# A change to a kernel

A Trainium2 kernel in raw Bass. Each change is traced through the code before it is run; then its result is given, and at the end why.

## The inputs

From the reference program:

~~~python
kernel_name = 'mk_adaln_d2_jaxref_r8_3ee3b4'
~~~

The reference program's inputs, by name, type and shape:

~~~text
L0_attn_x: float32 [1, 2048, 256]
L0_attn_Wq: float32 [256, 256]
L0_attn_bq: float32 [256]
L0_attn_Wk: float32 [256, 256]
L0_attn_bk: float32 [256]
L0_attn_Wv: float32 [256, 256]
L0_attn_bv: float32 [256]
L0_ffn_router_w: float32 [8, 256]
L0_ffn_gate_w: float32 [8, 256, 176]
L0_ffn_up_w: float32 [8, 256, 176]
L0_ffn_down_w: float32 [8, 176, 256]
L0_ffn_s_gate_w: float32 [256, 352]
L0_ffn_s_gate_b: float32 [352]
L0_ffn_s_up_w: float32 [256, 352]
L0_ffn_s_up_b: float32 [352]
L0_ffn_s_down_w: float32 [352, 256]
L0_ffn_s_down_b: float32 [256]
L0_c: float32 [1, 256]
L0_wmod: float32 [256, 1536]
L1_attn_A_l: float32 [32, 32]
L1_attn_r_l: float32 [1]
L1_attn_B_l: float32 [32, 32]
L1_attn_C_l: float32 [32, 32]
L1_ffn_weight: float32 [256, 256]
L1_ffn_bias: float32 [256]
L1_c: float32 [1, 256]
L1_wmod: float32 [256, 1536]
~~~

## The kernel

This version passes the check below. Parts that the changes do not touch are left out, as marked.

~~~python
from contextlib import ExitStack
import concourse.bass as bass
import numpy as np
from concourse import mybir
F32 = mybir.dt.float32
BF16 = mybir.dt.bfloat16
F32R = mybir.dt.float32r
I32, U32 = mybir.dt.int32, mybir.dt.uint32
ALU = mybir.AluOpType
ACT = mybir.ActivationFunctionType
AX = mybir.AxisListType
P = 128
T, D = 2048, 256
KT = D // P
NT = T // P
CH = 512
NC = T // CH
TPC = CH // P
H, DH = 16, 16
G = 4
NG = H // G
NU = NC * NG
MT = T // P
HALF = 64
BLK = 3
KR = BLK * DH
NM = 2
Q_PART = (0, 0, 1)
K_PART = (0, 1, 0)
HP = H // 2
GP = G // 2
LOADS = 2 * BLK
SLOTS = 6
VW = 32
E, I, SI = 8, 176, 352
# ... lines 36 to 38 left out
S_ROWS = [min(P, SI - P * s) for s in range(ST)]
DX = 32
PARTS = ((0, NT - TPC), (NT - TPC, TPC))
# ... lines 42 to 48 left out
GU_PIECES = ((0, 2), (2, 4), (4, 6), (6, E))
EPS = 1e-5
LEAD = 5
# ... lines 52 to 58 left out
AHEAD = 4
BEFORE = FILL.index(("i", 10))
MI = G * TPC
# ... lines 62 to 67 stand in the diff
    base = -(-nc.sbuf_base // 64) * 64
    top = [base]
    def region(nbytes):
# ... lines 71 to 76 left out
    def new(name, shape, dt=F32):
        n = int(np.prod(shape[1:])) * (2 if dt == BF16 else 4)
        return at(name, shape, dt, region(n))
    with ctx:
        x = new("x", [P, NT, D])
        early = region(E * GW * 4)
        hT_reg, wv_reg, wq_reg = early, early + KT * T * 4, early + KT * T * 4 + (KT + 1) * D * 4
        ident = new("ident", [P, P])
# ... lines 85 to 87 left out
        rows0 = new("rows0", [P, 6, D])
        GCA, GSA, GA, GB, MCB, MSB = range(6)
        mcol = [new(f"mcol{n}", [P, 12]) for n in range(2)]
        mv0, rs0 = new("mv0", [P, NT, 2]), new("rs0", [P, NT])
        mv1, rs1 = new("mv1", [P, TPC, 2]), new("rs1", [P, TPC])
        bn_st = new("bn_st", [P, TPC, 6])
        veps = new("veps", [P, TPC])
        m05 = new("m05", [P, TPC])
        c_col = [new(f"c_col{n}", [P, KT]) for n in range(2)]
        c_sil = [new(f"c_sil{n}", [P, KT]) for n in range(2)]
        bq_col, bk_col = new("bq_col", [P, KT]), new("bk_col", [P, KT])
# ... lines 99 to 105 stand in the diff
        AT_sb, BT_sb, CT_sb = new("AT_sb", [DX, DX]), new("BT_sb", [DX, DX]), new("CT_sb", [DX, DX])
        r_col = new("r_col", [P, 1])
        k_reg = region(H * T * 2)
        q_reg = region(4 * G * CH * 2)
        qp_reg = region(KT * 3 * T * 2)
        p_reg = region(2 * G * CH * 4)
        e_reg = region(8192)
        v_reg = region(MT * H * VW * 4)
        hT = at("hT", [P, KT, T], F32, hT_reg)
        kst = at("kst", [P, HP, T], F32R, k_reg)
        qst = at("qst", [P, 4, GP, CH], F32R, q_reg)
        q32 = at("q32", [P, 2, CH], F32, q_reg + 8192)
        parts = at("parts", [P, SLOTS, 2, CH], F32R, qp_reg)
        prob = at("prob", [P, 2, G, CH], F32, p_reg)
        o_x = at("o_x", [P, MI, VW], F32, e_reg)
        att_t = at("att_t", [P, TPC, G, DH], F32, e_reg + 2048)
        ga_q = at("ga_q", [P, NG, DH], F32, e_reg + 3072)
# ... lines 123 to 157 left out
        before_bf, ones_bf = little("before_bf", [P, P], BF16), little("ones_bf", [P, P], BF16)
# ... lines 159 to 161 left out
        chosen = little("chosen", [P, NT, E], BF16)
# ... lines 163 to 176 left out
        for n, (home, (_, tiles)) in enumerate(zip((v2, v3 + 6144), PARTS)):
            small = [home]
            sorts.append(dict(
                over=little(f"over{n}", [P, E, tiles]), tiles_of=little(f"tiles_of{n}", [P, E]),
                earlier=little(f"earlier{n}", [P, E, E]), first=little(f"first{n}", [P, E]),
                place=little(f"place{n}", [P, tiles, E]), own=little(f"own{n}", [P, tiles, E]),
# ... lines 183 to 216 left out
        ps = ctx.enter_context(nc.psum_tensor("ps", [P, 8, CH], F32))
# ... lines 218 to 236 left out
        mx_ps, mx_read, nmx_s = sem("mx_ps"), sem("mx_read"), sem("nmx_s")
        nmT_s, nm_step, nm_s = sem("nmT_s"), sem("nm_step"), sem("nm_s")
        sc_ps, p_s, pv_s, o_s = sem("sc_ps"), sem("p_s"), sem("pv_s"), sem("o_s")
        rec_s, att_step, att_in, att_s = sem("rec_s"), sem("att_step"), sem("att_in"), sem("att_s")
# ... lines 241 to 244 left out
        tables_s, zero_s, zero_in = sem("tables_s"), sem("zero_s"), sem("zero_in")
        h_hi_s, h_full_s, h_lo_s, htm_s = sem("h_hi_s"), sem("h_full_s"), sem("h_lo_s"), sem("htm_s")
        lg_ps, rt, lg_s, exp_s, chosen_s = sem("lg_ps"), sem("rt"), sem("lg_s"), sem("exp_s"), sem("chosen_s")
        sort_ps, slot_s, owner_s = sem("sort_ps"), sem("slot_s"), sem("owner_s")
        placed = [sem(f"placed{n}") for n in range(len(PARTS))]
# ... lines 250 to 282 left out
            return n, slice(P * (i - TILES[0] * n), P * (i - TILES[0] * n + 1))
        def gather_of(d, j, k):
# ... lines 285 to 290 stand in the diff
        def two(ap):
            return ap.rearrange("p (j d) -> p j d", j=2)
        @block.sync
        def _(sp):
# ... lines 295 to 303 left out
            sp.dma_start(bv_row[:], bv.unsqueeze(0).to_broadcast([P, D])).then_inc(wv_in, 16)
            for dst, src in ((c_col[1][:], c1.rearrange("o (k p) -> p (o k)", p=P)),
                             (rw[:], routerT.rearrange("(k p) e -> p k e", p=P)),
                             (AT_sb[:], AT), (BT_sb[:], BT), (CT_sb[:], CT), (r_col[:], r_l.unsqueeze(0).to_broadcast([P, 1]))):
                sp.dma_start(dst, src, allow_slow_non_contiguous=True).then_inc(small_in, 16)
            sp.wait_ge(bias0, 1)
            for b_sb, b in ((bg, sg_b), (bu, su_b)):
                sp.dma_start(b_sb[:, 0:ST - 1], b[0:(ST - 1) * P].rearrange("(t p) -> p t", p=P),
                             allow_slow_non_contiguous=True).then_inc(small_in, 16)
                sp.dma_start(b_sb[0:S_ROWS[-1], ST - 1:ST], b[(ST - 1) * P:SI].unsqueeze(1)).then_inc(small_in, 16)
# ... lines 314 to 327 left out
            def load_q(g, c):
                for b in range(2):
                    for r in range(BLK):
                        row = HALF * b + DH * r
                        sp.dma_start(qst[row:row + DH, g, :, :].bitcast(F32),
                                     qd[Q_PART[r]].rearrange("(h b d) n -> b d h n", b=2, d=DH)[b][
                                         :, GP * g:GP * (g + 1), bass.ts(c, CH)]).then_inc(q_in, 16)
            def store_max(slot, halves=range(2)):
                for b in halves:
                    row = HALF * b + KR
                    rows = qst[row:row + NM, slot, :, :].bitcast(F32).rearrange("p k (j n) -> p (k j) n", j=TPC)
                    for q in range(NQ):
                        at_ = QD * q + MI * b
                        sp.dma_start(rows[:, :, QD * q:QD * (q + 1)], nmT[at_:at_ + MI, :]).then_inc(nm_in, 16)
# ... lines 342 to 362 left out
            def zero_slots(lo, hi):
                for n in range(len(TILES)):
                    a, b = max(lo - TILES[0] * n, 0), min(hi - TILES[0] * n, TILES[n])
                    if a < b:
                        sp.dma_start(x_slots[n].rearrange("(t p) d -> p t d", p=P)[:, a:b, :],
                                     zero[:].unsqueeze(1).to_broadcast([P, b - a, D])).then_inc(zero_in, 16)
# ... lines 369 to 414 left out
            for v in range(G, NU):
# ... lines 416 to 418 left out
                sp.wait_ge(sc_ps, G * MT * (v - NG + 1))
# ... lines 420 to 425 left out
                if v == G:
                    load_shared(ffw_in[0])
                    sp.wait_ge(vb_s, MT // 2)
# ... lines 429 to 431 left out
                if v == NU - 1:
                    sp.wait_ge(sc_ps, G * MT * (NU - NG + 1))
# ... lines 434 to 439 left out
            def load_tile(i):
                n, rows = tile_rows(i)
                sp.wait_ge(placed[n], 16 * 2 * PARTS[n][1])
# ... lines 443 to 446 left out
                sp.dma_start(xg[:, i % XB, :], x_slots[n][rows, :]).then_inc(xg_in[i % XB], 16)
            def store_tile(i):
                n, rows = tile_rows(i)
                sp.wait_ge(yv_s, i + 1)
                sp.dma_start(y_slots[n][rows, :], ysb[:, i % YB, :]).then_inc(y_out[i % YB], 16)
# ... lines 452 to 456 left out
            for i in range(TS + 2):
                if i >= 2:
                    store_tile(i - 2)
                if i + 6 < TS:
# ... lines 461 to 467 stand in the diff
                    sp.dma_start(sdb_row[:], sd_b.unsqueeze(0).to_broadcast([P, D])).then_inc(l1_in, 16)
                    sp.dma_start(b1_row[:], b1.unsqueeze(0).to_broadcast([P, D])).then_inc(l1_in, 16)
# ... lines 470 to 478 left out
        def _(pe):
            def mod_columns(n, wmod_n, bank, cols, done):
                for j in cols:
                    for k in range(KT):
                        last = nc.tensor.matmul(ps[:, bank, j:j + 1], wmod_n[:, k, P * j:P * (j + 1)],
                                                c_sil[n][:, k:k + 1], start=k == 0, stop=k == KT - 1)
                last.then_inc(done, 1)
# ... lines 486 to 514 left out
            def ring(entry, parts=range(2)):
                g = RING.index(entry)
                which, i = entry
                bank = 6 + g % 2
# ... lines 519 to 564 left out
            def maxima(g, i, p, n):
                if not isinstance(n, int) or n >= 2:
                    pe.wait_ge(mx_read, n - 1)
                a, j, m = i // (2 * TPC), i // 2 % TPC, 2 * (i % 2) + p
                for b in range(2):
                    rows = slice(HALF * b, HALF * b + KR)
# ... lines 571 to 577 stand in the diff
                    nxt = t + LEAD < MI
                    i = (t + LEAD) % MI
                    v, vg = (u + 1, (g + 1) % NG) if nxt else (u + 2, (g + 2) % NG)
                    if run and i == 0:
                        pe.wait_ge(q_in, (u + 3) * (16 * LOADS))
                        if first:
                            pe.wait_ge(kst_in[1], 32 * LOADS)
# ... lines 585 to 601 stand in the diff
                            maxima(vg, i, p, pairs + p)
                    def weigh_before():
                        if t == 0 and not first:
                            weigh((g - 1) % NG, MT - 1)
                        if t >= 1:
                            pe.wait_ge(p_s, u * (G * MT) + G * t)
                            if t == 1 and not first:
                                pe.wait_ge(o_s, u)
# ... lines 610 to 613 left out
                    if t in halved:
                        pe.wait_ge(p_s, u * (G * MT) + G * t)
                        weigh_half(g if t else (g - 1) % NG, (t - 1) % MT, 0)
# ... lines 617 to 619 left out
                    if t in halved:
                        weigh_half(g if t else (g - 1) % NG, (t - 1) % MT, 1).then_inc(pv_s, 1)
# ... lines 622 to 643 left out
            def first_maxima(i):
# ... lines 645 to 651 left out
                if i >= 2:
                    pe.wait_ge(mx_read, i - 1)
                for b in range(2):
                    rows = slice(HALF * b, HALF * b + KR)
                    last = nc.tensor.matmul(ps[:, 2 * p + b, :], qst[rows, 0, a, P * j:P * (j + 1)],
                                            kst[rows, a, CH * m:CH * (m + 1)], start=True, stop=True)
                last.then_inc(mx_ps, 1)
            for i in range(2 * MI):
# ... lines 660 to 663 left out
            for i in range(LEAD):
                for p in range(2):
                    maxima(1, i, p, 2 * MI + 2 * i + p)
# ... lines 667 to 669 left out
            pe.wait_ge(vb_s, MT // 2)
            pe.wait_ge(vconst, 1)
# ... lines 672 to 678 stand in the diff
                for j in range(TPC):
                    last = nc.tensor.transpose(ps[:, bank, P * j:P * (j + 1)], src[:, j, P * ft:P * (ft + 1)], ident[:])
                last.then_inc(tr_ps, 1)
            def turn1(c, ft):
                if c or ft:
                    pe.wait_ge(h_full_s, KT * c + ft)
# ... lines 685 to 696 stand in the diff
                        for a, b in ((hT_pair(0, k, c), rw_hi), (hT_pair(0, k, c), rw_lo), (hT_pair(1, k, c), rw_hi)):
# ... lines 698 to 721 stand in the diff
                rows = S_ROWS[s]
                m = 0
                for k in range(KT):
                    for wp, hp in PASSES:
                        last = nc.tensor.matmul(ps[0:rows, bank + n % 2, :], parts_[wp][:, k, P * s:P * s + rows],
# ... lines 727 to 729 left out
            def down(n):
                c, s = divmod(n, ST)
                rows = S_ROWS[s]
                if s == 0:
                    if c:
                        pe.wait_ge(y_read, c)
                    else:
                        pe.wait_ge(o_s, NU)
                for part, (a, b) in enumerate(((hid_hi, sd_hi), (hid_hi, sd_lo), (hid_lo, sd_hi))):
                    if part == 0:
                        pe.wait_ge(hid_hi_s, n + 1)
                    if part == 2:
                        pe.wait_ge(hid_lo_s, n + 1)
                    for j in range(TPC):
                        last = nc.tensor.matmul(ps[:, 6 + j // 2, D * (j % 2):D * (j % 2 + 1)],
                                                a[0:rows, n % 2, P * j:P * (j + 1)], b[0:rows, s, :],
                                                start=s == 0 and part == 0 and j % 2 == 0,
                                                stop=s == ST - 1 and part == 2, skip_group_check=True)
                last.then_inc(hid_used, 1)
# ... lines 749 to 762 stand in the diff
            pe.wait_ge(tables_s, 3)
            pe.wait_ge(h_full_s, KT * (NC - 1))
            hidden((sg_hi, sg_lo), 0, 0).then_inc(g_ps, 1)
# ... lines 766 to 783 stand in the diff
                if i:
                    pe.wait_ge(tl_s, i)
                for ft in range(KT):
                    last = nc.tensor.transpose(ps[:, 0, P * ft:P * (ft + 1)], xg[:, i % XB, P * ft:P * (ft + 1)], ident[:])
                last.then_inc(tin_ps, 1)
            for n in range(ST * NC):
# ... lines 790 to 801 stand in the diff
            turn_in(1)
            def gate_up(i, e):
# ... lines 804 to 815 left out
            def turn_hidden(i):
                pe.wait_ge(hdt_s, i + 1)
# ... lines 818 to 824 stand in the diff
            def down_tile(i, e):
                pe.wait_ge(hh_s, i + 1)
# ... lines 827 to 834 left out
                                                start=m == 0, stop=m == 5)
                        m += 1
# ... lines 837 to 842 stand in the diff
                if j == 2:
                    pe.wait_ge(row_s, 1)
# ... lines 845 to 853 left out
            def l1_turn(n, d):
                done = L1_ORDER.index((n, d))
                if done:
                    pe.wait_ge(hc_s, KT * done)
                for ft, bank in enumerate((1, 5)):
                    turn(ln(n, d), ft, bank, xhs[d % 2])
# ... lines 860 to 878 left out
            def l1_product(d, right, done, free):
                for half in range(2):
# ... lines 881 to 886 left out
                    last.then_inc(done, 1)
# ... lines 888 to 937 left out
            def end_product(m, h, right, done):
# ... lines 939 to 946 left out
                last.then_inc(done, 1)
# ... lines 948 to 973 left out
        def _(act):
# ... lines 975 to 1012 left out
            for entry in FILL:
# ... lines 1014 to 1019 left out
                if which == "v":
                    if n == 0:
                        act.wait_ge(vconst, 1)
                    nc.scalar.activation(vp[:, :, 2 * n:2 * n + 2, :, 0:DH],
                                         ps[:, 6 + g % 2, :].rearrange("p (j g k d) -> p g j k d", j=2, g=NG, k=G),
                                         ACT.Copy).then_inc(ring_read, 1)
                else:
                    nc.scalar.activation(mrow[:, 2 * n:2 * n + 2, :].rearrange("p a d -> p (a d)"), ps[:, 6 + g % 2, :],
                                         ACT.Copy).then_inc(ring_read, 1)
# ... lines 1029 to 1035 stand in the diff
                    for k in range(G):
# ... lines 1037 to 1049 stand in the diff
                                     gu_raw[:, lo:hi].rearrange("p e k n i -> p (e k n i)"), ACT.Copy).then_inc(gu_hi_s, 1)
            router_exp(2)
            act.wait_ge(ffw_in[1], 16 * 2 * KT)
            act.wait_ge(pv_s, MT * NU)
            for n in range(ST * NC):
                c, s = divmod(n, ST)
                rows = S_ROWS[s]
# ... lines 1057 to 1059 left out
                nc.scalar.activation(sig[0:rows, n % 2, :], ps[0:rows, n % 2, :], ACT.Silu,
                                     bias=bg[0:rows, s:s + 1]).then_inc(sig_s, 1)
# ... lines 1062 to 1064 left out
                nc.scalar.activation(hid_hi[0:rows, n % 2, :], hid[0:rows, n % 2, :], ACT.Copy).then_inc(hid_hi_s, 1)
# ... lines 1066 to 1098 left out
            def l1_modulate(n, d):
                col = 0 if n == 2 else 6
                act.wait_ge(mcol_ready, 3)
                for ft, bank in enumerate((1, 5)):
                    act.wait_ge(tr_ps, KT * ln(n, d) + ft + 1)
                    nc.scalar.activation(hTc[d % 2][:, ft, :], ps[:, bank, :], ACT.Identity,
                                         scale=mcol[1][:, col + 2 + ft:col + 3 + ft],
                                         bias=mcol[1][:, col + ft:col + 1 + ft]).then_inc(hc_s, 1)
# ... lines 1107 to 1126 left out
            def end_modulate(m, h):
                for ft in range(KT):
                    act.wait_ge(e_tr, 2 * m + h + 1)
                    col = 6 * m
                    nc.scalar.activation(hTe[:, ft, D * h:D * (h + 1)], ps[:, 4 * h, D * ft:D * (ft + 1)], ACT.Identity,
                                         scale=mcol[1][:, col + 2 + ft:col + 3 + ft],
                                         bias=mcol[1][:, col + ft:col + 1 + ft]).then_inc(e_hc, 1)
# ... lines 1134 to 1143 left out
        def _(dve):
            steps = [0]
            def then(ins):
                steps[0] += 1
                ins.then_inc(rows_step, 1)
                dve.wait_ge(rows_step, steps[0])
# ... lines 1150 to 1164 left out
            def normalise(n, c):
                q = ln(n, c)
                dve.wait_ge(rs_s, 2 * (q + 1))
                if n:
                    dve.wait_ge(tr_ps, KT * q)
                    if n == 1 and c:
                        dve.wait_ge(htm_s, 2 * c - 1)
                elif c >= 2:
                    dve.wait_ge(tr_ps, KT * (q - 1))
                for j in range(TPC):
                    t = TPC * c + j
                    mean, rs = (mv0[:, t, 0:1], rs0[:, t:t + 1]) if n == 0 else (mv1[:, j, 0:1], rs1[:, j:j + 1])
                    dst = xh[:, q % 2, j, :] if n == 0 else (xh1 if n == 1 else xhs[c % 2])[:, j, :]
                    nc.vector.tensor_scalar(dst, x_cols(t), mean, rs, ALU.subtract, ALU.mult).then_inc(xh_s, 1)
# ... lines 1179 to 1222 left out
            def reduce_pair(i, p, n):
# ... lines 1224 to 1226 left out
                nc.vector.tensor_reduce(own, ps[:, 2 * p:2 * p + 2, :], AX.X, ALU.max).then_inc(mx_read, 1)
            def negative_max(v):
                dve.wait_ge(mx_read, (v + 1) * (2 * MI))
                nc.vector.tensor_reduce(nmx[:, 0:MI], mxp[:], AX.X, ALU.max, negate=True).then_inc(nmx_s, 1)
# ... lines 1231 to 1236 left out
            def leave_output(u):
                dve.wait_ge(pv_s, (u + 1) * MT)
                if isinstance(u, int) and u == NU - 1:
                    dve.wait_ge(att_step, 2 * u)
# ... lines 1241 to 1249 stand in the diff
                    v = u + 1 if t + LEAD < MI else u + 2
                    run = (t + LEAD < MI and ahead >= 1) or (t + LEAD >= MI and ahead >= 2)
                    if t == 1 and not first:
                        leave_output(u - 1)
                    if run:
                        for p in range(2):
                            reduce_pair(i, p, v * (2 * MI) + 2 * i + p)
                            if i == 0 and p == 0:
                                turn_max(v - 1)
                    if t + LEAD == MI - 1 and ahead >= 1:
# ... lines 1260 to 1267 stand in the diff
                m, a, j, p = i // (2 * TPC), i // TPC % 2, i % TPC, i % 2
                dve.wait_ge(mx_ps, i + 1)
                own = mxp[:].rearrange("p (b i) m -> p b i m", b=2)[:, :, TPC * a + j, m]
                nc.vector.tensor_reduce(own, ps[:, 2 * p:2 * p + 2, :], AX.X, ALU.max).then_inc(mx_read, 1)
            for i in range(2 * MI):
                reduce_first(i)
            negative_max(0)
            for i in range(LEAD):
                for p in range(2):
                    reduce_pair(i, p, 2 * MI + 2 * i + p)
                    if i == 0 and p == 0:
                        turn_max(0)
            unit(0, True, 2)
            for u in range(1, NU - 2):
                unit(u, False, 2)
            def halves(c, ft, bank):
                i = KT * c + ft
                dve.wait_ge(tr_ps, KT * ln(1, c) + ft + 1)
                if i == 0:
                    dve.wait_ge(sc_ps, G * MT * (NU - 1))
                    dve.wait_ge(pv_s, MT * (NU - 2))
                if i >= 2:
                    dve.wait_ge(h_lo_s, i - 1)
# ... lines 1291 to 1295 left out
                nc.vector.tensor_scalar(h32[ft][:], ps[:, bank, :], scale, shift, ALU.mult, ALU.add).then_inc(h_full_s, 1)
# ... lines 1297 to 1301 left out
            def router_logits(c, bank, col):
                all_e = [P, TPC, E]
                logit = ps[:, bank, col:col + TPC * E].rearrange("p (t e) -> p t e", e=E)
                dve.wait_ge(lg_ps, c + 1)
                rt_then(nc.vector.tensor_reduce(r4[:], logit, AX.X, ALU.max))
                rt_then(nc.vector.tensor_copy(ce[:], logit))
                nc.vector.tensor_tensor(lg[:], ce[:], r4[:].unsqueeze(2).to_broadcast(all_e), ALU.subtract).then_inc(lg_s, 1)
            def router_ranks(c):
                all_e = [P, TPC, E]
                cmp_a, cmp_b = cmp1[c == NC - 1], cmp2[c == NC - 1]
                own_rank = rank[:, TPC * c:TPC * (c + 1), :]
                dve.wait_ge(exp_s, c + 1)
                rt_then(nc.vector.tensor_reduce(r4[:], pr[:], AX.X, ALU.add))
                rt_then(nc.vector.reciprocal(r4b[:], r4[:]))
                rt_then(nc.vector.tensor_tensor(pr[:], pr[:], r4b[:].unsqueeze(2).to_broadcast(all_e), ALU.mult))
                other = pr[:].unsqueeze(2).to_broadcast([P, TPC, E, E])
                own = pr[:].unsqueeze(3).to_broadcast([P, TPC, E, E])
                nc.vector.tensor_tensor(cmp_a[:], other, own, ALU.is_gt)
                rt_then(nc.vector.tensor_tensor(cmp_b[:], other, own, ALU.is_equal))
                rt_then(nc.vector.tensor_tensor(cmp_b[:], cmp_b[:], tri[:].unsqueeze(1).to_broadcast([P, TPC, E, E]), ALU.mult))
                rt_then(nc.vector.tensor_tensor(cmp_a[:], cmp_a[:], cmp_b[:], ALU.add))
                rt_then(nc.vector.tensor_reduce(own_rank, cmp_a[:], AX.X, ALU.add))
                nc.vector.tensor_scalar(chosen[:, TPC * c:TPC * (c + 1), :], own_rank, 2.0, None, ALU.is_lt).then_inc(chosen_s, 1)
            def router(c, bank, col):
                router_logits(c, bank, col)
                router_ranks(c)
            def shares(c):
# ... lines 1329 to 1333 left out
                rt_then(nc.vector.reciprocal(r4b[:], r4[:]))
                for k, top in enumerate((top0, top1)):
                    rt_then(nc.vector.tensor_tensor(share[:, TPC * c:TPC * (c + 1), k], top[:], r4b[:], ALU.mult))
            def sort(part):
# ... lines 1338 to 1345 stand in the diff
                                                       count[:, 0:tiles].unsqueeze(1).to_broadcast([P, E, tiles]),
                                                       ALU.mult, ALU.is_gt))
                rt_then(nc.vector.tensor_reduce(s["tiles_of"][:], s["over"][:], AX.X, ALU.add))
                rt_then(nc.vector.tensor_tensor(s["earlier"][:], s["tiles_of"][:].unsqueeze(1).to_broadcast([P, E, E]), tri[:],
                                                ALU.mult))
                rt_then(nc.vector.tensor_reduce(first[:], s["earlier"][:], AX.X, ALU.add))
                rt_then(nc.vector.scalar_tensor_tensor(s["place"][:], first[:].unsqueeze(1).to_broadcast([P, tiles, E]), float(P),
                                                       earlier_tokens, ALU.mult, ALU.add))
                for k in range(2):
                    rt_then(nc.vector.scalar_tensor_tensor(s["own"][:], own_rank, float(k), s["place"][:], ALU.is_equal, ALU.mult))
                    rt_then(nc.vector.tensor_reduce(s["slot"][:, :, k], s["own"][:], AX.X, ALU.add))
                nc.vector.tensor_copy(slots[:, t0:t0 + tiles, :], s["slot"][:]).then_inc(slot_s, 1)
                n = TILES[part]
                rt_then(nc.vector.tensor_tensor(s["begun"][:], count[0:1, 0:n].unsqueeze(2).to_broadcast([1, n, E]),
                                                first[0:1].unsqueeze(1).to_broadcast([1, n, E]), ALU.is_ge))
                rt_then(nc.vector.tensor_reduce(s["ends"][:], s["begun"][:], AX.X, ALU.add))
                nc.vector.tensor_scalar(owner[:, first_tile:first_tile + n], s["ends"][:], -1.0, None, ALU.add).then_inc(owner_s, 1)
# ... lines 1363 to 1367 left out
            def both_halves(c):
                for ft in range(KT):
                    halves(c, ft, 1)
            def beside_last_but_one(t):
                if t == 11:
                    begin_feed()
                if t == 12:
                    normalise(1, 0)
            unit(NU - 2, False, 1, beside=beside_last_but_one)
# ... lines 1377 to 1383 stand in the diff
            router(0, 2, 0)
            shares(0)
            normalise(1, 1)
            both_halves(1)
            statistics(1, 2)
            router(1, 2, 32)
            shares(1)
# ... lines 1391 to 1398 stand in the diff
                flat = "p e k n i -> p (e k n i)"
                nc.vector.tensor_tensor(gu_lo[:, lo:hi].rearrange(flat), gu_raw[:, lo:hi].rearrange(flat),
                                        gu_hi[:, lo:hi].bitcast(F32).rearrange(flat), ALU.subtract).then_inc(gu_lo_s, 1)
# ... lines 1402 to 1410 left out
            def beside_shared(n):
                if n == 1:
                    dve.wait_ge(pv_s, MT * (NU - 1))
                    sort(0)
# ... lines 1415 to 1417 left out
                if n == 3:
                    normalise(1, NC - 1)
# ... lines 1420 to 1424 left out
                if n == 7:
                    dve.wait_ge(pv_s, MT * NU)
                    router_logits(NC - 1, 5, 0)
                if n == 8:
# ... lines 1429 to 1436 stand in the diff
                dve.wait_ge(sig_s, n + 1)
                dve.wait_ge(u_ps, n + 1)
                if n >= 2:
                    dve.wait_ge(hid_lo_s, n - 1)
                full = hid[0:rows, n % 2, :]
                nc.vector.scalar_tensor_tensor(full, ps[0:rows, 2 + n % 2, :], bu[0:rows, s:s + 1], sig[0:rows, n % 2, :],
# ... lines 1443 to 1445 left out
                nc.vector.tensor_tensor(hid_lo[0:rows, n % 2, :], full, hid_hi[0:rows, n % 2, :].bitcast(F32),
# ... lines 1447 to 1492 left out
            def leave_bw():
                dve.wait_ge(bwT_ps, 1)
                nc.vector.tensor_tensor(bwT[:], ps[:, 1, :].rearrange("p (k o) -> p k o", k=KT),
                                        rows1[:, GB1, :].unsqueeze(1).to_broadcast([P, KT, D]), ALU.mult).then_inc(bwT_s, 1)
# ... lines 1497 to 1508 left out
            def first_tokens():
                dve.wait_ge(xh_s, TPC * (ln(2, 0) + 1))
                dve.wait_ge(placed[1], 16 * 2 * PARTS[1][1])
# ... lines 1512 to 1531 left out
            def add_product(d, half, ready, done):
                dve.wait_ge(ready, 2 * d + half + 1)
                xs = x_cols(d * TPC + 2 * half, 2)
                nc.vector.tensor_tensor(xs, xs, ps[:, 6 + half, :], ALU.add).then_inc(done, 1)
# ... lines 1536 to 1556 left out
            def beside_tile(i):
# ... lines 1558 to 1604 left out
                if i == 47:
                    normalise(2, 1)
            input_rest(0)
# ... lines 1608 to 1613 stand in the diff
                if 1 <= i <= TS:
                    hidden_rest(i - 1)
# ... lines 1616 to 1635 left out
            def end_add(h, ready, done):
                dve.wait_ge(ready, 2 * (NC - 1) + h + 1)
                nc.vector.tensor_tensor(x[:, half_tiles(h), :], x[:, half_tiles(h), :], two(ps[:, 2 + h, :]),
                                        ALU.add).then_inc(done, 1)
                dve.wait_ge(done, 2 * (NC - 1) + h + 1)
# ... lines 1641 to 1664 left out
            normalise(3, 2)
# ... lines 1666 to 1675 left out
        def _(pool):
            setup = [0]
            def then(ins):
                setup[0] += 1
# ... lines 1680 to 1685 stand in the diff
            pool.wait_ge(consts, 1)
            nc.gpsimd.memset(ones[:], 1.0).then_inc(ones_s, 1)
            v_flat = vp[:].rearrange("p g t k w -> p (g t k) w")
            nc.gpsimd.memset(v_flat[:, :, DH + 1:VW], 0.0)
            nc.gpsimd.memset(v_flat[:, :, DH], 1.0).then_inc(vconst, 1)
            def deviation(n, c):
# ... lines 1692 to 1697 left out
                nc.gpsimd.tensor_tensor(rs[:, cols], veps[:], m05[:], ALU.pow).then_inc(rs_s, 1)
# ... lines 1699 to 1730 left out
            for f, (which, n) in enumerate(FILL):
# ... lines 1732 to 1741 left out
                elif n == 2:
# ... lines 1743 to 1751 left out
            def gates_by_head():
                for k in range(G):
                    rows = slice(QD * k, QD * (k + 1))
                    last = nc.gpsimd.tensor_copy(ga_q[rows], rows0[rows, GA, :].rearrange("p (g k d) -> p g k d", g=NG, k=G)[:, :, k, :])
                then(last)
# ... lines 1757 to 1762 stand in the diff
                pool.wait_ge(att_step, u * 2 + 1)
                nc.gpsimd.tensor_tensor(flat, flat, ga_q[:, g, :].unsqueeze(1).to_broadcast([P, MI, DH]),
                                        ALU.mult).then_inc(att_step, 1)
            def add_attention(u):
                c, g, w = u // NG, u % NG, G * DH
                pool.wait_ge(att_in, 16 * G * NQ * (u + 1))
# ... lines 1769 to 1779 left out
            def router_constants():
                nc.gpsimd.tensor_copy(rw_hi[:], rw[:]).then_inc(tables_s, 1)
                pool.wait_ge(tables_s, 1)
                nc.gpsimd.tensor_tensor(rw_lo[:], rw[:], rw_hi[:].bitcast(F32), ALU.subtract).then_inc(tables_s, 1)
            def sort_tables():
# ... lines 1785 to 1788 left out
                nc.gpsimd.iota(count[:], [[1, 32]], base=0, channel_multiplier=0,
                               allow_small_or_imprecise_dtypes=True).then_inc(tables_s, 1)
                pool.wait_ge(tables_s, 3)
# ... lines 1792 to 1808 left out
            def down_gated():
                pool.wait_ge(ffw_in[2], 32)
                flat = d_raw[:].rearrange("p e n d -> p (e n) d")
                gated(flat, IH).then_inc(down_s, 1)
                pool.wait_ge(down_s, 1)
            def down_rounded():
                pool.wait_ge(sc_ps, G * MT * (NU - NG + 2))
# ... lines 1816 to 1818 left out
            def tokens_by_row(c):
                dst = h_tm[c == NC - 1][:, TPC * c if c < NC - 1 else 0:TPC * (c + 1) if c < NC - 1 else TPC, :]
                pool.wait_ge(xh_s, TPC * (ln(1, c) + 1))
                if c == 0:
                    pool.wait_ge(pv_s, MT * (NU - 2))
                nc.gpsimd.tensor_tensor(dst, xh1[:], rows0[:, MCB, :].unsqueeze(1).to_broadcast([P, TPC, D]), ALU.mult).then_inc(htm_s, 1)
                pool.wait_ge(htm_s, 2 * c + 1)
                nc.gpsimd.tensor_tensor(dst, dst, rows0[:, MSB, :].unsqueeze(1).to_broadcast([P, TPC, D]), ALU.add).then_inc(htm_s, 1)
            def input_rest(c):
                for ft in range(KT):
                    i = KT * c + ft
                    pool.wait_ge(h_full_s, i + 1)
                    nc.gpsimd.tensor_tensor(hT_lo[:, CH * i:CH * (i + 1)], h32[ft][:],
                                            hT_hi[:, c, ft, :].bitcast(F32), ALU.subtract).then_inc(h_lo_s, 1)
# ... lines 1833 to 1864 left out
            def place(part, tiles):
                pool.wait_ge(slot_s, part + 1)
                pool.wait_ge(htm_s, 2 * (NC - 1 + part))
                pool.wait_ge(zero_in, 16 * ZERO_DMAS)
                for t in tiles:
                    for k in range(2):
# ... lines 1871 to 1879 stand in the diff
            pool.wait_ge(pv_s, MT * NU)
            tokens_by_row(NC - 1)
            place(1, range(PARTS[1][1]))
            pool.wait_ge(gb1_s, 1)
            for c in range(NC):
                pool.wait_ge(y_read, c + 1)
                xs = x[:, TPC * c:TPC * (c + 1), :]
                nc.gpsimd.tensor_tensor(xs, xs, gsd[:].unsqueeze(1).to_broadcast([P, TPC, D]), ALU.add).then_inc(xsd_s, 1)
            def gather(d, tiles):
                part = 0 if d < NC - 1 else 1
                for b in range(YB):
                    pool.wait_ge(y_out[b], 16 * len([i for i in range(sum(TILES[:part + 1])) if i % YB == b]))
                for j in tiles:
# ... lines 1893 to 1899 left out
            def add_feed_bias(d):
                pool.wait_ge(xh_s, TPC * (ln(3, d) + 1))
                xs = x[:, TPC * d:TPC * (d + 1), :]
                nc.gpsimd.tensor_tensor(xs, xs, gb1[:].unsqueeze(1).to_broadcast([P, TPC, D]), ALU.add).then_inc(xb_s, 1)
            def end_deviation(m, h):
# ... lines 1905 to 1909 left out
                nc.gpsimd.tensor_tensor(rse[:, cols], vee[:, cols], m05[:, cols], ALU.pow).then_inc(e_rs, 1)
# ... lines 1911 to 1932 left out
            for h in range(2):
                pool.wait_ge(e_xh, 4 + 2 * (h + 1))
                xs = x[:, half_tiles(h), :]
                nc.gpsimd.tensor_tensor(xs, xs, gb1[:].unsqueeze(1).to_broadcast([P, 2, D]), ALU.add).then_inc(xb_s, 1)
# ... lines 1937 to 1960 left out
~~~

## The check

Each version is built for the chip and then run in the instruction-level simulator with its race detector on. The run must end, and the outputs must be finite and agree with the reference within bounds. A version can fail by a data race, a semaphore race, a deadlock, NaN or inf, wrong values, a read of memory that it has not written, or a refusal by the build. The simulator fills memory that was never written with NaN and refuses most reads of bytes that still belong to an earlier tile.

## Change 1, to the kernel above

~~~diff
--- before.py
+++ after.py
@@ -62,6 +62,7 @@
 QD = 32
 NQ = P // QD
 MAX_LOADS = 2 * NQ
+RING4 = (NU - 2) * G * MT + G * (MI - LEAD)
 def build(nc, x_in, wq, bq, wk, bk, wv, bv, routerT, gate_w, up_w, down_w, sg_w, sg_b, su_w, su_b,
           sd_w, sd_b, c0, wmod0, AT, r_l, BT, CT, w1, b1, c1, wmod1, out):
     ctx = ExitStack()
@@ -99,7 +100,7 @@
         mxp = new("mxp", [P, MI, NC])
         nmx, nmT = new("nmx", [P, QD]), new("nmT", [P, QD])
         nmp = new("nmp", [P, QD], F32R)
-        rec = new("rec", [P, MI])
+        rec, neg1 = new("rec", [P, MI]), new("neg1", [P, MI])
         rw = new("rw", [P, KT, E])
         rw_hi, rw_lo = new("rw_hi", [P, KT, E], F32R), new("rw_lo", [P, KT, E], F32R)
         bg, bu = new("bg", [P, ST]), new("bu", [P, ST])
@@ -285,6 +286,10 @@
             return (TPC * d + j) * 2 + k
         def x_cols(t, n=1):
             return x[:].rearrange("p t d -> p (t d)")[:, bass.ds(t * D, n * D)]
+        def score_bank(n):
+            return (4, 5, 6)[n % 3] if n < RING4 else (5, 6, 4, 3)[(n - RING4) % 4]
+        def sort_cols(part):
+            return (4, 5)[part], 128 * part
         END = TPC * (NC - 1)
         def half_tiles(h):
             return slice(END + 2 * h, END + 2 * h + 2)
@@ -461,7 +466,6 @@
                     load_tile(i + 6)
                 if i in (0, 2, 4):
                     cols = slice(CH * (i // 2), CH * (i // 2 + 1))
-                    sp.wait_ge(placed[1], 16 * 2 * PARTS[1][1])
                     sp.dma_start(wmod1_sb[:, :, cols], wmod1_v[:, :, cols]).then_inc(mod1_in, 16)
                 if i == 16:
                     sp.wait_ge(row_ps, 3)
@@ -571,7 +575,7 @@
                     last = nc.tensor.matmul(ps[:, 2 * p + b, :], qst[rows, g, a, P * j:P * (j + 1)],
                                             kst[rows, GP * g + a, CH * m:CH * (m + 1)], start=True, stop=True)
                 last.then_inc(mx_ps, 1)
-            def unit(u, g, ahead, first=False, beside=None, banks=(4, 5, 6), halved=()):
+            def unit(u, g, ahead, first=False, beside=None, halved=()):
                 pe.wait_ge(nm_in, (u + 1) * (16 * MAX_LOADS))
                 for t in range(MT):
                     run = (t + LEAD < MI and ahead >= 1) or (t + LEAD >= MI and ahead >= 2)
@@ -585,17 +589,15 @@
                             pe.wait_ge(kst_one[1], 16 * 2 * NM)
                     pairs = v * (2 * MI) + 2 * i
                     def score(k):
-                        n = G * t + k
-                        done = u * (G * MT) + n
-                        bank = banks[(done if len(banks) == 3 else n) % len(banks)]
-                        if len(banks) == 3 and done >= 3:
+                        done = u * (G * MT) + G * t + k
+                        if done == RING4 + 3:
+                            pe.wait_ge(mx_read, NU * (2 * MI))
+                        elif done > RING4 + 3:
+                            pe.wait_ge(p_s, done - 3)
+                        elif done >= 3:
                             pe.wait_ge(p_s, done - 2)
-                        elif n >= len(banks):
-                            pe.wait_ge(p_s, done - len(banks) + 1)
-                        elif n == 0 and not first:
-                            pe.wait_ge(p_s, done)
                         rows = slice(HALF * (k % 2), HALF * (k % 2) + KR + NM)
-                        nc.tensor.matmul(ps[:, bank, :], kst[rows, GP * g + k // 2, P * t:P * (t + 1)],
+                        nc.tensor.matmul(ps[:, score_bank(done), :], kst[rows, GP * g + k // 2, P * t:P * (t + 1)],
                                          qst[rows, g, k // 2, :], start=True, stop=True).then_inc(sc_ps, 1)
                     def next_maxima(p):
                         if run:
@@ -672,7 +674,7 @@
             pe.wait_ge(kst_one[0], 16 * 2 * NM)
             pe.wait_ge(q32_s, len(ITEMS) - EASY)
             unit(0, 0, 2, first=True)
-            for u in range(1, NU - 3):
+            for u in range(1, NU - 2):
                 unit(u, u % NG, 2, halved=range(2, MT) if u >= 2 else ())
             def turn(q, ft, bank, src):
                 pe.wait_ge(xh_s, TPC * (q + 1))
@@ -685,12 +687,13 @@
                 turn(ln(1, c), ft, 1, xh1)
             def hT_pair(part, k, c):
                 return (hT_hi[:, c, k, :], hT_lo[:, (c * KT + k) * CH:(c * KT + k + 1) * CH])[part]
-            def logits(c, bank, col):
-                pe.wait_ge(h_lo_s, KT * (c + 1))
-                pe.wait_ge(tables_s, 2)
-                if c:
-                    pe.wait_ge(lg_s, c)
-                for j in range(TPC):
+            def logits(c, bank, col, tiles=range(TPC)):
+                if 0 in tiles:
+                    pe.wait_ge(h_lo_s, KT * (c + 1))
+                    pe.wait_ge(tables_s, 2)
+                    if c:
+                        pe.wait_ge(lg_s, c)
+                for j in tiles:
                     n = 0
                     for k in range(KT):
                         tokens = slice(P * j, P * (j + 1))
@@ -698,24 +701,24 @@
                             last = nc.tensor.matmul(ps[:, bank, col + E * j:col + E * (j + 1)], a[:, tokens], b[:, k, :],
                                                     start=n == 0, stop=n == 3 * KT - 1)
                             n += 1
-                last.then_inc(lg_ps, 1)
-            unit(NU - 3, 1, 2)
+                if TPC - 1 in tiles:
+                    last.then_inc(lg_ps, 1)
             def beside_last_but_one(t):
                 if t == 15:
                     turn1(0, 0)
             def beside_last(t):
                 if t == 0:
                     turn1(0, 1)
-                if t == 2:
-                    logits(0, 2, 0)
+                if 2 <= t < 6:
+                    logits(0, 2, 0, (t - 2,))
                 if t in (7, 8):
                     turn1(1, t - 7)
-                if t == 10:
-                    logits(1, 2, 32)
+                if 10 <= t < 14:
+                    logits(1, 2, 32, (t - 10,))
                 if t in (13, 14):
                     turn1(2, t - 13)
-            unit(NU - 2, 2, 1, beside=beside_last_but_one)
-            unit(NU - 1, 3, 0, beside=beside_last, banks=(4, 5, 6, 3))
+            unit(NU - 2, 2, 1, beside=beside_last_but_one, halved=range(2, MI - LEAD))
+            unit(NU - 1, 3, 0, beside=beside_last)
             PASSES = ((0, 0), (0, 1), (1, 0))
             def hidden(parts_, bank, n):
                 c, s = divmod(n, ST)
@@ -749,14 +752,13 @@
             def sort(part):
                 t0, tiles = PARTS[part]
                 pe.wait_ge(chosen_s, (t0 + tiles) // TPC)
-                if part:
-                    pe.wait_ge(slot_s, part)
+                bank, col = sort_cols(part)
                 flat = chosen[:].rearrange("p t e -> p (t e)")
-                nc.tensor.matmul(ps[:, 4, 0:E * tiles], before_bf[:], flat[:, E * t0:E * (t0 + tiles)], start=True, stop=False,
-                                 skip_group_check=True)
+                nc.tensor.matmul(ps[:, bank, col:col + E * tiles], before_bf[:], flat[:, E * t0:E * (t0 + tiles)], start=True,
+                                 stop=False, skip_group_check=True)
                 for t in range(tiles):
-                    last = nc.tensor.matmul(ps[:, 4, E * (t + 1):E * (tiles + 1)].rearrange("p (t e) -> p t e", e=E), ones_bf[:],
-                                            chosen[:, t0 + t, :].unsqueeze(1).to_broadcast([P, tiles - t, E]),
+                    last = nc.tensor.matmul(ps[:, bank, col + E * (t + 1):col + E * (tiles + 1)].rearrange("p (t e) -> p t e", e=E),
+                                            ones_bf[:], chosen[:, t0 + t, :].unsqueeze(1).to_broadcast([P, tiles - t, E]),
                                             start=False, stop=t == tiles - 1, skip_group_check=True)
                 last.then_inc(sort_ps, 1)
             pe.wait_ge(shared_s, 3)
@@ -766,18 +768,20 @@
             pe.wait_ge(p_s, NU * G * MT)
             weigh(NG - 1, MT - 1)
             hidden((sg_hi, sg_lo), 0, 1).then_inc(g_ps, 1)
-            logits(2, 2, 64)
+            logits(2, 5, 64)
             def beside_shared(n):
                 if n == 1:
                     sort(0)
                 if n in (4, 5):
-                    if n == 5:
+                    if n == 4:
+                        pe.wait_ge(lg_s, NC - 1)
+                    else:
                         pe.wait_ge(h_full_s, KT * (NC - 1) + 1)
                     turn(ln(1, NC - 1), n - 4, 5, xh1)
                 if n == 7:
                     pe.wait_ge(h_full_s, KT * NC)
-                    logits(NC - 1, 5, 0)
-                if n == 9:
+                    logits(NC - 1, 5, 0, range(0, TPC // 2))
+                if n == 11:
                     sort(1)
             def turn_in(i):
                 pe.wait_ge(xg_in[i % XB], 16 * (i // XB + 1))
@@ -790,12 +794,12 @@
                 if n >= 2:
                     pe.wait_ge(t_s, n - 1)
                     hidden((sg_hi, sg_lo), 0, n).then_inc(g_ps, 1)
-                if n == 0:
-                    pe.wait_ge(lg_s, NC - 1)
                 hidden((su_hi, su_lo), 2, n).then_inc(u_ps, 1)
                 beside_shared(n)
                 if n >= 1:
                     down(n - 1)
+                if n == 7:
+                    logits(NC - 1, 5, 0, range(TPC // 2, TPC))
             pe.wait_ge(t_s, ST * NC - 1)
             turn_in(0)
             down(ST * NC - 1)
@@ -818,7 +822,7 @@
                 if i:
                     pe.wait_ge(hl_s, i)
                 else:
-                    pe.wait_ge(slot_s, 2)
+                    pe.wait_ge(slot_s, 1)
                 for n in range(2):
                     last = nc.tensor.transpose(ps[0:IH, 4, P * n:P * (n + 1)], hdt[:, i % 2, IH * n:IH * (n + 1)], ident[:])
                 last.then_inc(ht_ps, 1)
@@ -837,6 +841,7 @@
                 last.then_inc(d_ps, 1)
             def row1(j):
                 if j == 0:
+                    pe.wait_ge(slot_s, 2)
                     pe.wait_ge(t_s, ST * NC)
                     pe.wait_ge(mod1_in, 48)
                     pe.wait_ge(cb_ready, 2)
@@ -1029,7 +1034,7 @@
             def router_exp(c):
                 act.wait_ge(lg_s, c + 1)
                 nc.scalar.activation(pr[:], lg[:], ACT.Exp).then_inc(exp_s, 1)
-            def unit(u, first, ahead, exps={}, banks=(4, 5, 6)):
+            def unit(u, first, exps={}):
                 for t in range(MT):
                     if t in exps:
                         router_exp(exps[t])
@@ -1037,13 +1042,11 @@
                         act.wait_ge(sc_ps, u * (G * MT) + G * t + k + 1)
                         if k == 0 and not (first and t < 2):
                             act.wait_ge(pv_s, u * MT + t - 1)
-                        nc.scalar.activation(prob[:, t % 2, k, :], ps[:, banks[((u * MT if len(banks) == 3 else 0) * G + G * t + k) % len(banks)], :], ACT.Exp,
+                        nc.scalar.activation(prob[:, t % 2, k, :], ps[:, score_bank(u * (G * MT) + G * t + k), :], ACT.Exp,
                                              scale=DH ** -0.5).then_inc(p_s, 1)
-            unit(0, True, 2)
-            for u in range(1, NU - 2):
-                unit(u, False, 2)
-            unit(NU - 2, False, 1)
-            unit(NU - 1, False, 0, exps={4: 0, 12: 1}, banks=(4, 5, 6, 3))
+            for u in range(NU - 1):
+                unit(u, u == 0)
+            unit(NU - 1, False, exps={7: 0, 15: 1})
             def gate_up_rounded(i):
                 lo, hi = GU_PIECES[i]
                 nc.scalar.activation(gu_hi[:, lo:hi].rearrange("p e k n i -> p (e k n i)"),
@@ -1241,9 +1244,6 @@
                 else:
                     dve.wait_ge(nm_s, u + 2)
                 nc.vector.transpose(o_x[:].rearrange("p t w -> p (t w)"), ps[:, 7, :]).then_inc(o_s, 1)
-            def invert_sums(u):
-                dve.wait_ge(o_s, u + 1)
-                nc.vector.reciprocal(rec[:], o_x[:, :, DH]).then_inc(rec_s, 1)
             def unit(u, first, ahead, beside=None):
                 for t in range(MT):
                     i = (t + LEAD) % MI
@@ -1260,8 +1260,6 @@
                         negative_max(u + 1)
                         if ahead == 1:
                             turn_max(u + 1)
-                    if t == 2 and not first:
-                        invert_sums(u - 1)
                     if beside:
                         beside(t)
             def reduce_first(i):
@@ -1338,8 +1336,9 @@
                 t0, tiles = PARTS[part]
                 s, first_tile = sorts[part], TILES[0] * part
                 own_rank = rank[:, t0:t0 + tiles, :]
-                earlier_tokens = ps[:, 4, 0:E * tiles].rearrange("p (t e) -> p t e", e=E)
-                tokens_of = ps[:, 4, E * tiles:E * (tiles + 1)]
+                bank, col = sort_cols(part)
+                earlier_tokens = ps[:, bank, col:col + E * tiles].rearrange("p (t e) -> p t e", e=E)
+                tokens_of = ps[:, bank, col + E * tiles:col + E * (tiles + 1)]
                 first = s["first"]
                 dve.wait_ge(sort_ps, part + 1)
                 rt_then(nc.vector.scalar_tensor_tensor(s["over"][:], tokens_of.unsqueeze(2).to_broadcast([P, E, tiles]), 1.0 / P,
@@ -1377,7 +1376,6 @@
             halves(0, 0, 1)
             leave_output(NU - 2)
             halves(0, 1, 1)
-            invert_sums(NU - 2)
             statistics(1, 1)
             dve.wait_ge(zero_in, 16 * ZERO_DMAS)
             dve.wait_ge(tables_s, 3)
@@ -1391,8 +1389,7 @@
             normalise(1, 2)
             both_halves(2)
             leave_output(NU - 1)
-            invert_sums(NU - 1)
-            router(2, 2, 64)
+            router(2, 5, 64)
             def gate_up_rest(i):
                 lo, hi = GU_PIECES[i]
                 dve.wait_ge(gu_hi_s, i + 1)
@@ -1429,8 +1426,6 @@
                     router_ranks(NC - 1)
                 if n == 9:
                     gate_up_rest(3)
-                if n == 10:
-                    sort(1)
             for n in range(ST * NC):
                 s = n % ST
                 rows = S_ROWS[s]
@@ -1608,6 +1603,7 @@
             shares(NC - 1)
             add_shared(NC - 1)
             input_rest(1)
+            sort(1)
             for i in range(TS + 2):
                 if i < TS:
                     gated_tile(i)
@@ -1680,6 +1676,7 @@
                 ins.then_inc(res_step, 1)
                 pool.wait_ge(res_step, setup[0])
             then(nc.gpsimd.memset(m05[:], -0.5))
+            then(nc.gpsimd.memset(neg1[:], -1.0))
             then(nc.gpsimd.memset(ident[:], 0.0))
             nc.gpsimd.affine_select(ident[:], ident[:], [[-1, P]], ALU.not_equal, 1.0, base=0,
                                     channel_multiplier=1).then_inc(consts, 1)
@@ -1757,6 +1754,8 @@
             def gate_attention(u):
                 g = u % NG
                 flat = att_u[:].rearrange("p j q d -> p (j q) d")
+                pool.wait_ge(o_s, u + 1)
+                nc.gpsimd.tensor_tensor(rec[:], o_x[:, :, DH], neg1[:], ALU.pow).then_inc(rec_s, 1)
                 pool.wait_ge(rec_s, u + 1)
                 nc.gpsimd.tensor_tensor(flat, o_x[:, :, 0:DH], rec[:].unsqueeze(2).to_broadcast([P, MI, DH]),
                                         ALU.mult).then_inc(att_step, 1)
@@ -1871,9 +1870,9 @@
                         nc.gpsimd.indirect_dma_start(
                             x_slots[part], bass.IndirectOffsetOnAxis(ap=slots[:, PARTS[part][0] + t, k:k + 1], axis=0),
                             h_tm[part][:, t, :], None).then_inc(placed[part], 16)
-            place(0, range(0, 3))
+            place(0, range(0, 1))
             deviation(1, NC - 1)
-            place(0, range(3, 7))
+            place(0, range(1, 7))
             pool.wait_ge(sc_ps, G * MT * NU)
             input_rest(NC - 1)
             place(0, range(7, PARTS[0][1]))
~~~

### Trace

1. The diff, hunk by hunk.
 - `RING4` is a new constant, 14*64 + 4*11 = 940.
 - `neg1` [P,16] is allocated beside `rec`.
 - `score_bank` and `sort_cols` choose PSUM banks 3 to 6 for scores, and 4 or 5 for sorting.
 - The sync queue loses `sp.wait_ge(placed[1], ...)` before the `wmod1_sb` loads.
 - The PE `unit` loses `banks`, and `score` gets new waits on `p_s` and `mx_read`.
 - Unit NU-3 joins the halved loop, and NU-2 gets `halved=range(2, MI - LEAD)`.
 - `logits` takes `tiles`; chunks 0 and 1 are spread over t=2..5 and t=10..13, and chunk 2 goes to bank 5.
 - PE `sort(1)` moves to n=11, in bank 5 from column 128.
 - The `lg_s` wait moves to n=4, chunk 3 logits split in two, the `slot_s` wait of `turn_hidden` goes from 2 to 1, and `row1` gets a `slot_s` wait for 2.
 - ACT: `exps={4: 0, 12: 1}` becomes `{7: 0, 15: 1}`, and banks come from `score_bank`.
 - DVE: `invert_sums` goes, router 2 reads bank 5, and `sort(1)` moves after `input_rest(1)`.
 - Pool: `neg1` memset, a `pow` into `rec`, and `place(0)` is split differently around `deviation`.

2. Does the score ring reuse a bank early where it changes? Scores 937, 938 and 939 use banks 5, 6 and 4 (937%3=1, 938%3=2, 939%3=0). Score 940 uses bank 5 and waits `p_s` >= 938, so score 937 has been read. Score 941 uses bank 6 with 939, and score 942 uses bank 4 with 940. Score 943 uses bank 3 after `mx_read` >= 16*32 = 512, which covers every maximum. Score 944 uses bank 5 after `p_s` >= 941, so 940 has been read. The last, 1023, is (83%4)=3, bank 3. ACT indexes with the same function, so the ring closes.

3. Can the `mx_read` wait block? Score 943 is unit 14, t=11, k=3. With `ahead` 1 the last maxima run at t=10, so all 512 are issued earlier. DVE reduces them in its own t=10 trip, and its `leave_output(13)` needs `pv_s` 224, met from unit 14's t=0. No cycle arises here.

4. Is `rec` ordered after its move? Pool writes `neg1` under `then`, whose `res_step` wait closes that. `gate_attention` waits `o_s` u+1, issues the `pow`, then waits `rec_s` u+1 before multiplying. `rec` for the next unit follows the `att_step` wait of the previous one in Pool's order. `o_x` is read earlier on Pool than the multiply it precedes, and both operands are SBUF. The `pow` operation already serves `rs` on this engine. This place closes.

5. Do the spread logits corrupt each other? Each tile's group has its own `start` and `stop` and finishes before the next tile's group. The Trainium skill's PSUM page says a starting matmul clears bits, not data, so finished columns stay. `lg_ps` rises only with tile 3, so DVE reads bank 2 after the last write. Chunk 1's first tile waits `lg_s` 1, after chunk 0 was copied out. The columns close.

6. What of ACT's `router_exp(0)` at t=7 of unit 15? It needs `lg_s` 1, hence `lg_ps` 1, which PE posts at t=5. `halves(0,1)` depends on `turn1(0, 1)` at t=0, and `leave_output(NU - 2)` on `pv_s` 240. PE at t=7 enters `turn1(1, 0)`, which waits on `normalise(1, 1)`; DVE runs that after `router(0, 2, 0)`, which waits `exp_s` 1. ACT reaches t=7 after the scores of t=6, which PE issued in trip 6. ACT therefore supplies `exp_s` 1 and the chain opens.

7. What of `router_exp(1)` at t=15? PE in trip 13 calls `beside_last(13)`: `if 10 <= t < 14` issues tile 3 of chunk 1, posting `lg_ps` 2, and then `if t in (13, 14): turn1(2, t - 13)` calls `turn1(2, 0)`. That reaches `turn`, with `pe.wait_ge(xh_s, TPC * (q + 1))` for q = ln(1,2). The needed increments come from `normalise(1, 2)`.

8. When does DVE run `normalise(1, 2)`? Its printed order is `both_halves(1)`, `statistics(1, 2)`, `router(1, 2, 32)`, `shares(1)`, `normalise(1, 2)`. `router` calls `router_ranks(1)`, which begins with `dve.wait_ge(exp_s, c + 1)`, that is `exp_s` >= 2. `exp_s` rises once per `router_exp`, so the second comes only from `router_exp(1)`.

9. When does ACT reach `router_exp(1)`? The loop is `for t in range(MT): if t in exps: router_exp(exps[t])`, so it stands after all four exponentials of t=14. The first of those waits `sc_ps` >= 15*64 + 56 + 1 = 1017. PE issues score number 1016 only in trip 14, because `score` uses `G * t + k` with that trip's t. PE is held in trip 13.

10. Is there a release elsewhere? The place of `beside(t)` inside PE's trip is left out, but any place within trip 13 precedes trip 14. `normalise` alone increments `xh_s` in the printed lines, and the DVE queue is in order, so it cannot pass `router_ranks(1)`. The cycle is PE (t=13) on DVE `xh_s`, DVE on ACT `exp_s` 2, ACT on PE `sc_ps` 1017. With the former key 12, ACT needed only the scores of t=11, which PE had issued before its t=13 stop.

11. Remaining places. `sort(1)` in bank 5 uses columns 128 to 168 after `chosen_s` 4, when the logits of chunk 3 have been read. The full-bank `turn` at n=4 waits `lg_s` 3, after the chunk 2 copy. The removed `placed[1]` wait may have guarded bytes under `wmod1_sb`; the line giving its address is left out, so nothing is decided there. In any case the run stops in unit 15, before the tile phase.

12. Weighing: the cycle of steps 7 to 10 holds on every schedule, since each link is an in-order queue and a wait with one source. The unsettled `wmod1_sb` overlap would come later. The forecast is a hang in the last attention unit.

Verdict before the run: it deadlocks (chance of passing: 3 in 100).

### Result

The version deadlocked.

~~~text
DeadlockException: Deadlock detected!
simulate(): machine quiescent with 57 timeline(s) still parked — deadlock:
  core 0 I-13197: parked on SemWait { wait: SyncWait { sync_type: semaphore, id: 155, ant_name: Some("sc_ps"), wait_mode: sem_ge_imm, wait_value: Some(1017), wait_reg: None }, receive_overhead_ns: 4 }
  core 0 I-15263: parked on SemWait { wait: SyncWait { sync_type: semaphore, id: 183, ant_name: Some("exp_s"), wait_mode: sem_ge_imm, wait_value: Some(2), wait_reg: None }, receive_overhead_ns: 7 }
  core 0 I-16794: parked on SemWait { wait: SyncWait { sync_type: semaphore, id: 177, ant_name: Some("h_full_s"), wait_mode: sem_ge_imm, wait_value: Some(5), wait_reg: None }, receive_overhead_ns: 35 }
[cut]
~~~

## Trying a fix

Steps 7 to 10 found this. ACT is parked on `sc_ps` 1017, before `router_exp(1)`; DVE on `exp_s` 2 in `router_ranks(1)`. `h_full_s` 5 fits Pool's `input_rest(2)`. The message is cut before PE's `xh_s` wait. Key 13 needs only scores PE has issued; key 12 would block its `p_s` 1012.

~~~diff
--- before.py
+++ after.py
@@ -1047,5 +1047,5 @@
             for u in range(NU - 1):
                 unit(u, u == 0)
-            unit(NU - 1, False, exps={7: 0, 15: 1})
+            unit(NU - 1, False, exps={7: 0, 13: 1})
             def gate_up_rounded(i):
                 lo, hi = GU_PIECES[i]
~~~

At key 13 ACT has posted `p_s` 1012, the largest count that PE's scores and weighing of trip 13 ask for. PE can then issue the fourth tile of `logits(1, 2, 32, ...)`, DVE answers with `lg_s` 2, and ACT posts `exp_s` 2, which frees `normalise(1, 2)`. No count or space changes. The risk is what the hang hid: the dropped `placed[1]` wait before `wmod1_sb`, and `sort(1)` late on DVE beside left-out lines. Chance of passing: 77 in 100.

The patched version passed the check.

The passed run confirms that key 13 opens the cycle and that the hidden risks named in the forecast, the dropped `placed[1]` wait and the late `sort(1)`, do not fail this check; the patched version was not run on a chip. The patch cures the fault, keeps the rest of the change, and gives up two trips of the later key: `router_exp(1)` again stands before the exponentials of t=13 and t=14. The remark in the try that key 12 would block rests on the place of `beside(t)` in PE's trip, which is left out: with key 12 ACT stops at `p_s` 1008, and PE is held only if the scores or the weighing of trip 13 stand before the logits. No other printed place needs mending.

## Why change 1 failed

The rule is in the code: each engine's queue runs in order, so a step that one engine needs in order to go on may not stand behind a wait that is met only by what that engine issues after it has gone on.

Before the change, `logits(1, 2, 32)` was complete at t=10 and ACT's key was 12, after scores already issued by PE.

A chip would hang too (not run): the Trainium skill's PSUM page states strict FIFO for the ScalarE and VectorE queues and program order for matmuls.

The trace in hindsight. The forecast was right. Steps 7 to 10 decided it, and they hold; the PE link rests on the code. Recounts agree: `RING4` 940, score 943 at unit 14 t=11 k=3, 512 for `mx_read`, sorting columns 128 to 168. Step 11 left the removed `placed[1]` wait open because the address of `wmod1_sb` is not printed. The patched version keeps that removal and passed the simulator, which settles it for the check only. No second fault was named, and the run showed none.

To carry over. When a step on one in-order queue is moved to a later loop trip, list what its new place waits for, and check that the producer of that does not first wait on an engine parked for the moved step's own increment.
